# A change to a kernel

A Trainium2 kernel in raw Bass. Each change is traced through the code before it is run; then its result is given, and at the end why.

## The inputs

From the reference program:

~~~python
kernel_name = 'mk_cond_resid_d4_seqx_r2_4bebe5'
~~~

The reference program's inputs, by name, type and shape:

~~~text
x: float32 [32, 128, 2048]
cond_128: float32 [32, 128]
fside_S_0: float32 [128]
L0_cond_W0: float32 [128, 128]
L0_cond_b0: float32 [128]
L0_cond_W1: float32 [128, 128]
L0_cond_b1: float32 [128]
L0_cond_W2: float32 [128, 8]
L0_cond_b2: float32 [8]
L0_cond_weight: float32 [8, 128, 128, 1]
L0_cond_bias_k: float32 [8, 128]
L1_cond_weight: float32 [128, 32, 9]
L1_cond_c_weight: float32 [128, 128]
L2_cond_W0: float32 [128, 128]
L2_cond_b0: float32 [128]
L2_cond_W1: float32 [128, 128]
L2_cond_b1: float32 [128]
L2_cond_W2: float32 [128, 8]
L2_cond_b2: float32 [8]
L2_cond_weight: float32 [8, 128, 128, 1]
L2_cond_bias_k: float32 [8, 128]
L3_cond_W0: float32 [128, 128]
L3_cond_b0: float32 [128]
L3_cond_W1: float32 [128, 128]
L3_cond_b1: float32 [128]
L3_cond_W2: float32 [128, 8]
L3_cond_b2: float32 [8]
L3_cond_weight: float32 [8, 128, 128, 1]
L3_cond_bias_k: float32 [8, 128]
~~~

## The kernel

This version passes the check below. Parts that the changes do not touch are left out, as marked.

~~~python
from contextlib import ExitStack
import concourse.bass as bass
from concourse import mybir
F32 = mybir.dt.float32
F32R = mybir.dt.float32r
ALU = mybir.AluOpType
ACT = mybir.ActivationFunctionType
AX_X = mybir.AxisListType.X
P = 128
B = 32
L = 2048
K = 8
PH = 4
G = 4
CG = P // G
T = L // PH
TAPS = 9
SHIFTS = 3
NL = 3
OG = 16
NOG = P // OG
EARLY_MIXES = 10
DMA = 16
PAIR = 2
UNITS = B // PAIR * PH
X_LOAD, X_SPLIT, LAYER0, X1_SPLIT, CONV, X2_SPLIT, OUTPUT, STORE = 8, 7, 6, 1, 0, -5, -6, -7
FIRST, LAST = -X_LOAD, UNITS - 1 - STORE
BODY = 8
LOOP_FROM, LOOP_TO = 2 * BODY, UNITS - BODY - 1
C_C0, C_D, C_E = 0, 4, 12
COLS = 16
# ... lines 32 to 34 left out
NET_COLS = N_W2 + NL * K
class Step:
    def __init__(self, i, r):
        self.i, self.r = i, r
        self.known = isinstance(i, int)
        self.u = BODY * i + r if self.known else None
    def has(self, lead):
        return not self.known or 0 <= self.u + lead < UNITS
    def is_first(self, lead, unit=0):
        return self.known and self.u + lead == unit
    def quarter(self, lead):
        return (self.r + lead) % PH
    def side(self, lead):
        return (self.r + lead) % 2
    def pair_side(self, lead):
        return (self.r + lead) // PH % 2
    def count(self, per, lead, extra=0):
        return self.i * (BODY * per) + (per * (self.r + lead) + extra)
    def uses(self, per, lead, extra=0):
        return self.i * (BODY // 2 * per) + (per * ((self.r + lead) // 2) + extra)
    def pairs(self, per, lead, extra=0):
        return self.i * (BODY // PH * per) + (per * ((self.r + lead) // PH) + extra)
def wait(eng, semaphore, value):
    if not isinstance(value, int) or value > 0:
        eng.wait_ge(semaphore, value)
def units_of(s, lead):
    unit = s.u + lead - (UNITS - 2 * PH) if s.known else -1
    if 0 <= unit < PH:
        late = [s.u + unit, s.u + unit + 1] if unit < PH // 2 else []
        return [Step(u // BODY, u % BODY) for u in late]
    return [s] if s.has(lead) else []
def vector_takes_x2_hi(s):
    return s.known and UNITS - 2 * PH <= s.u + X2_SPLIT < UNITS - PH
def scalar_hurries(s):
    return s.known and s.u + X2_SPLIT in (UNITS - 3, UNITS - 2)
def scalar_takes_x_hi(s):
    return s.known and s.u < -LAYER0 // 2
def has_spare(s, lead):
    return s.known and s.u + lead >= UNITS - 2
def of_last_pair(s, lead):
    return s.known and s.u + lead >= UNITS - PH
def y_of_unit(s, lead, y_sb, x_sb, x1_chan):
    if not of_last_pair(s, lead):
        return y_sb[s.side(lead)]
    return (x_sb + x1_chan)[s.quarter(lead)]
def of_unit(s, lead, buffers, spares):
    return (spares if has_spare(s, lead) else buffers)[s.side(lead)]
def share(s, total, first, end):
    if not s.known or not first <= s.u < end:
        return range(0)
    return range(total * (s.u - first) // (end - first), total * (s.u + 1 - first) // (end - first))
def mixes_of(s):
    return [EARLY_MIXES + n for n in share(s, NL * NOG - EARLY_MIXES, -LAYER0, -LAYER0 // 2)]
def pairs_of(s):
    return share(s, B // PAIR, -LAYER0 // 2, 0)
def run_steps(eng, body, first=FIRST):
    for u in range(first, LOOP_FROM):
        body(Step(u // BODY, u % BODY))
    with eng.Fori(LOOP_FROM // BODY, (LOOP_TO + 1) // BODY) as i:
        for r in range(BODY):
            body(Step(i, r))
    for u in range(LOOP_TO + 1, LAST + 1):
        body(Step(u // BODY, u % BODY))
def cond_resid_kernel(nc, x, net, b2, consts, mix, bias, conv, c_weight, w3, out):
    with ExitStack() as ctx:
        def sb(name, shape, dt=F32):
            return ctx.enter_context(nc.sbuf_tensor(name, shape, dt))
        def sem(name):
            return ctx.enter_context(nc.semaphore(name))
        def two(name, shape, dt=F32):
            return [sb(f"{name}{j}", shape, dt) for j in range(2)]
# ... lines 106 to 130 left out
        eye_sb, mask_sb, fside_sb = consts_sb[:, 0:P], consts_sb[:, P:P + OG], consts_sb[:, P + OG:]
        b2_sb = sb("b2_sb", [1, NL * K])
        bias_sb = sb("bias_sb", [K, NL, P])
        att3_sb = sb("att3_sb", [P, B])
        ones_sb = sb("ones_sb", [1, B])
        hid0 = sb("hid0", [P, NL, B])
        hid1 = sb("hid1", [P, NL, B])
        lmax = sb("lmax", [B, NL])
        lsub = sb("lsub", [B, NL, K])
        lexp = sb("lexp", [B, NL, K])
        lsum = sb("lsum", [B, NL])
        linv = sb("linv", [B, NL])
        att = sb("att", [B, NL, K, OG])
        att_hi = sb("att_hi", [P, NL, B], F32R)
        att_lo = sb("att_lo", [P, NL, B])
        att_t = sb("att_t", [K, NL, B])
        def part(buf, pattern, at, size):
            return buf[:].rearrange(pattern)[:, at:at + size]
        late = (x1_poly[1], "p g b t -> p (g b t)")
        conv_f = part(*late, 0, G * SHIFTS * P).rearrange("p (g s m) -> p g s m", g=G, s=SHIFTS)
        cw_sb = part(*late, 1536, G * P).rearrange("p (g m) -> p g m", g=G)
        w3_sb = part(*late, 2048, NOG * P).rearrange("p (g m) -> p g m", g=NOG)
        bias2_rows = part(*late, 3072, NOG * P)[0:K].rearrange("p (g m) -> p g m", g=NOG)
        c2_att = ctx.enter_context(nc.sbuf_tensor("c2_att", [P, NOG, B], F32))
        def halves(hi, lo, at):
            return [b[:, at:at + B * OG].rearrange("p (b o) -> p b o", b=B) for b in (hi, lo)]
# ... lines 157 to 160 left out
        def by_og(buf):
            return part(buf, flat, 0, NOG * P).rearrange("p (g m) -> p g m", g=NOG)
        mix_f = [by_og(y_sb[0]), by_og(x2_poly[0]), by_og(x2_poly[1])]
# ... lines 164 to 166 left out
        cond_sb = net_sb[:, N_COND:N_COND + B]
        w0_sb = net_sb[:, N_W0:N_W0 + NL * P].rearrange("p (n m) -> p n m", n=NL)
        w1_sb = net_sb[:, N_W1:N_W1 + NL * P].rearrange("p (n m) -> p n m", n=NL)
        w2_sb = net_sb[:, N_W2:N_W2 + NL * K].rearrange("p (n k) -> p n k", n=NL)
        b0_sb, b1_sb = net_sb[:, N_B0:N_B0 + NL], net_sb[:, N_B1:N_B1 + NL]
        a23_all = [buf[:].rearrange("p q b t -> p (q b t)").rearrange("p (n m) -> p n m", n=B)
                   for buf in x2_chan]
        def banks(name):
            return ctx.enter_context(nc.psum_tensor(name, [P, PAIR, 512], F32))
        l0_ps = banks("l0_ps")
        cv_ps = banks("cv_ps")
        y_ps = banks("y_ps")
        mix_ps = banks("mix_ps")
        net_loaded = sem("net_loaded")
        net2_loaded = sem("net2_loaded")
        consts_loaded = sem("consts_loaded")
        mix_loaded = [sem(f"mix_loaded{n}") for n in range(NL)]
        bias_loaded = sem("bias_loaded")
# ... lines 185 to 190 left out
        ones_set = sem("ones_set")
        chain = sem("chain")
        pool_chain = sem("pool_chain")
        gelus = sem("gelus")
        logits_less_max = sem("logits_less_max")
        att_ready = sem("att_ready")
        att_split = sem("att_split")
        att3_ready = sem("att3_ready")
        att_t_ready = sem("att_t_ready")
        spread_hi = [sem(f"spread_hi{n}") for n in range(NL)]
        spread_lo = [sem(f"spread_lo{n}") for n in range(NL)]
        mix_split = [sem(f"mix_split{n}") for n in range(NL)]
        setup_pe = sem("setup_pe")
        exp_done = sem("exp_done")
        mix_made = sem("mix_made")
        mix_out = sem("mix_out")
        bias_out = sem("bias_out")
# ... lines 208 to 213 left out
        zero_consts = sem("zero_consts")
# ... lines 215 to 232 left out
        ROWS_DMA = 4 * DMA
        prep_ps = [mix_ps[:, 0, :], mix_ps[:, 1, :], cv_ps[:, 0, :], cv_ps[:, 1, :]]
        RING = len(prep_ps)
        y_banks = [y_ps, mix_ps]
        d_ps = y_ps[:, 1, 96:96 + G * B].rearrange("p (g n) -> p g n", g=G)
        c2_ps = y_ps[:, 1, 256:256 + NOG * B].rearrange("p (g n) -> p g n", g=NOG)
        c0_ps, e_ps = y_ps[:, 0, 256:256 + B], y_ps[:, 0, 256 + B:256 + 2 * B]
        att_ps = [l0_ps[:, 0, 0:B], l0_ps[:, 1, 0:B], l0_ps[:, 1, B:2 * B]]
# ... lines 241 to 252 left out
        def split_x2_hi(eng, s, op, *identity):
            rows_back(eng, s)
            to = of_unit(s, X2_SPLIT, x2_hi, x2_hi_end)
            if not has_spare(s, X2_SPLIT):
                wait(eng, y_done, s.count(2, X2_SPLIT, -2))
            op(to[:], x2_chan[s.pair_side(X2_SPLIT)][:, s.quarter(X2_SPLIT)], *identity).then_inc(
                x2_hi_last if scalar_hurries(s) else x2_hi_done, 1)
        @block.sync
        def _(sp):
            def load(s):
                wait(sp, x_lo_done, s.count(1, X_LOAD, -1))
                sp.dma_start(x_sb[s.side(X_LOAD)][:],
                             x[bass.ds(s.pairs(PAIR, X_LOAD), PAIR), :, s.quarter(X_LOAD), :].rearrange(
                                 "b c t -> c b t")).then_inc(x_loaded[s.side(X_LOAD)], DMA)
            def store(s):
                if of_last_pair(s, STORE):
                    for k in range(PAIR):
                        sp.wait_ge(y_out, s.count(2, STORE, k + 1))
                        sp.dma_start(out[s.pairs(PAIR, STORE, k), :, s.quarter(STORE), :],
                                     y_of_unit(s, STORE, y_sb, x_sb, x1_chan)[:, k, :]).then_inc(stored[s.side(STORE)], DMA)
                    return
                wait(sp, y_out, s.count(2, STORE, 2))
                sp.dma_start(out[bass.ds(s.pairs(PAIR, STORE), PAIR), :, s.quarter(STORE), :].rearrange(
                    "b c t -> c b t"), y_of_unit(s, STORE, y_sb, x_sb, x1_chan)[:]).then_inc(stored[s.side(STORE)], DMA)
            sp.dma_start(net_sb[:, :N_W1], net[:, :N_W1]).then_inc(net_loaded, DMA)
            sp.dma_start(net_sb[:, N_W1:], net[:, N_W1:]).then_inc(net2_loaded, DMA)
            sp.dma_start(b2_sb[:], b2).then_inc(net2_loaded, DMA)
            sp.dma_start(consts_sb[:], consts).then_inc(consts_loaded, DMA)
            sp.dma_start(cw_sb, c_weight).then_inc(bias_loaded, DMA)
            sp.dma_start(bias_sb[:], bias[:, :NL * P].rearrange("k (n m) -> k n m", n=NL)).then_inc(bias_loaded, DMA)
            sp.dma_start(mix_f[0], mix[:, 0]).then_inc(mix_loaded[0], DMA)
            load(Step(-1, 0))
            for n in range(1, NL):
                sp.dma_start(mix_f[n], mix[:, n]).then_inc(mix_loaded[n], DMA)
            sp.dma_start(bias2_rows, bias[:, NL * P:].rearrange("k (g m) -> k g m", g=NOG)).then_inc(e_loaded, DMA)
            sp.dma_start(w3_sb, w3).then_inc(e_loaded, DMA)
            sp.dma_start(conv_f, conv).then_inc(conv_loaded, DMA)
            def step(s):
                if s.has(X_LOAD):
                    load(s)
                if s.has(LAYER0):
                    q, j = s.quarter(LAYER0), s.side(LAYER0)
                    wait(sp, x1_out, s.count(2, LAYER0, 2))
                    for g in range(G):
                        sp.dma_start(x1_poly[s.pair_side(LAYER0)][CG * q:CG * (q + 1), g],
                                     x1_chan[j][CG * g:CG * (g + 1)]).then_inc(remap1[j], DMA)
                for t in units_of(s, STORE):
                    store(t)
                if s.has(CONV):
                    g, j = s.quarter(CONV), s.side(CONV)
                    wait(sp, x2_out, s.count(2, CONV, 2))
                    for p in range(PH):
                        sp.dma_start(x2_chan[s.pair_side(CONV)][CG * g:CG * (g + 1), p],
                                     x2_poly[j][CG * p:CG * (p + 1)]).then_inc(
                                         last_rows[p] if s.is_first(CONV, UNITS - 1) else remap2[j], DMA)
            run_steps(sp, step, FIRST + 1)
            for j in range(2):
                sp.wait_ge(stored[j], DMA * ((UNITS - PH) // 2 + PAIR * PH // 2))
        @block.tensor
        def _(pe):
            pe.wait_ge(net_loaded, DMA)
            for n in range(NL):
                pe.matmul(y_ps[:, 0, B * n:B * (n + 1)], w0_sb[:, n, :], cond_sb, start=True,
                          stop=True).then_inc(setup_pe, 1)
            pe.wait_ge(net2_loaded, 2 * DMA)
            for n in range(NL):
                pe.wait_ge(gelus, n + 1)
                pe.matmul(y_ps[:, 1, B * n:B * (n + 1)], w1_sb[:, n, :], hid0[:, n, :], start=True,
                          stop=True).then_inc(setup_pe, 1)
            logits = y_ps[0:B, 0, 128:128 + NL * K]
            pe.wait_ge(ones_set, 1)
            pe.matmul(logits, ones_sb[:], b2_sb[:], start=True, stop=False, skip_group_check=True)
            for n in range(NL):
                pe.wait_ge(gelus, NL + n + 1)
                mm = pe.matmul(logits[:, K * n:K * (n + 1)], hid1[:, n, :], w2_sb[:, n, :], start=False, stop=True,
                               skip_group_check=True)
            mm.then_inc(setup_pe, 1)
            pe.wait_ge(bias_loaded, 2 * DMA)
            for g in range(G):
                pe.matmul(d_ps[:, g, :], cw_sb[:, g, :], cond_sb, start=True,
                          stop=True)
            pe.wait_ge(consts_loaded, DMA)
            for n in range(NL):
                pe.wait_ge(att_ready, 1 if n == 0 else 2)
                pe.matmul(att_ps[n], att[:, n].rearrange("b k o -> b (k o)"), eye_sb[0:B, 0:B], start=True,
                          stop=True).then_inc(setup_pe, 1)
            for n in range(NL):
                mm = pe.matmul(l0_ps[0:K, 1, 128 + B * n:128 + B * (n + 1)], att[:, n, :, 0], eye_sb[0:B, 0:B],
                               start=True, stop=True)
            mm.then_inc(setup_pe, 1)
            def keep_clock(products):
                for _ in range(products):
                    pe.matmul(l0_ps[:, 0, 0:SHIFTS * P], conv_hi[:, 0, 0, :],
                              conv_hi[:, 0].rearrange("p s m -> p (s m)"), start=True, stop=True)
            def mixture(n):
                layer, o = n // NOG, n % NOG
                if o == 0:
                    pe.wait_ge(mix_split[layer], 2)
                    pe.wait_ge(spread_hi[layer], 1)
                wait(pe, mix_out, n + 1 - RING)
                (w_hi, w_lo), (a_hi, a_lo) = mix_parts[layer], spread[layer]
                for k, (w, a) in enumerate(((w_hi, a_hi), (w_lo, a_hi), (w_hi, a_lo))):
                    if o == 0 and k == 2:
                        pe.wait_ge(spread_lo[layer], 1)
                    mm = pe.matmul(prep_ps[n % RING], w[:, o, :], a.rearrange("p b o -> p (b o)"), start=(k == 0),
                                   stop=(k == 2))
                mm.then_inc(mix_made, 1)
            def pair_product(m):
                if m == 0:
                    pe.wait_ge(mix_out, NL * NOG)
                wait(pe, m_out, m + 1 - RING)
                for k in range(PAIR):
                    n = PAIR * m + k
                    mm = pe.matmul(prep_ps[m % RING][:, P * k:P * (k + 1)], a23_all[0][:, n, :], a23_all[1][:, n, :],
                                   start=True, stop=True)
                mm.then_inc(m_made, 1)
            for n in range(NOG):
                mixture(n)
            pe.wait_ge(att_t_ready, 1)
            pe.matmul(c0_ps, bias_sb[:, 0, :], att_t[:, 0, :], start=True, stop=True)
            pe.wait_ge(e_loaded, 2 * DMA)
            for g in range(NOG):
                mm = pe.matmul(c2_ps[:, g, :], bias2_rows[:, g, :], att_t[:, 1, :], start=True, stop=True)
            mm.then_inc(setup_pe, 1)
            for n in range(NOG, EARLY_MIXES):
                mixture(n)
            pe.wait_ge(c2_att_ready, 1)
            pe.wait_ge(bias_out, 2)
            for n in range(1, NL):
                pe.matmul(e_ps, bias_sb[:, n, :], att_t[:, n, :], start=(n == 1), stop=False)
            for g in range(NOG):
                mm = pe.matmul(e_ps, w3_sb[:, g, :], c2_att[:, g, :], start=False, stop=(g == NOG - 1))
            mm.then_inc(setup_pe, 1)
            def layer0(s):
                pe.wait_ge(x_lo_done, s.count(1, LAYER0, 1))
                if s.quarter(LAYER0) == 0:
                    pe.wait_ge(a0_split, s.pairs(2, LAYER0, 2))
                if s.is_first(LAYER0):
                    pe.wait_ge(att_split, 4)
                    pe.wait_ge(att3_ready, 1)
                    pe.wait_ge(att_t_ready, 1)
                j, m = s.side(LAYER0), s.pair_side(LAYER0)
                for k in range(PAIR):
                    wait(pe, x1_out, s.count(2, LAYER0, k - 1))
                    for n, (w, a) in enumerate(((a0_hi, x_hi), (a0_lo, x_hi), (a0_hi, x_lo))):
                        mm = pe.matmul(l0_ps[:, k, 0:T], w[m][:, k, :], a[j][:, k, :], start=(n == 0), stop=(n == 2))
                    mm.then_inc(l0_done, 1)
            def convolve(s):
                pe.wait_ge(x1_lo_done, s.count(1, CONV, 1))
# ... lines 402 to 415 left out
            def output(s):
# ... lines 417 to 423 left out
                for k in range(PAIR):
# ... lines 425 to 427 left out
                    for n, (w, a) in enumerate(((m_hi, hi), (m_lo, hi), (m_hi, lo))):
                        mm = pe.matmul(ps[:, k, 0:T], w[m][:, k, :], a[:, k, :], start=(n == 0), stop=(n == 2))
                    mm.then_inc(y_done, 1)
            def step(s):
                if s.has(LAYER0):
                    layer0(s)
                if s.has(CONV):
                    convolve(s)
                for t in units_of(s, OUTPUT):
                    if t.is_first(OUTPUT, UNITS - PH):
                        keep_clock(10)
                    output(t)
                for n in mixes_of(s):
                    mixture(n)
                for m in pairs_of(s):
                    pair_product(m)
            run_steps(pe, step)
        @block.scalar
        def _(act):
            for layer, (bias, to) in enumerate(((b0_sb, hid0), (b1_sb, hid1))):
                act.wait_ge(setup_pe, NL * (layer + 1))
                for n in range(NL):
                    nc.scalar.activation(to[:, n, :], y_ps[:, layer, B * n:B * (n + 1)], ACT.Gelu,
                                         bias=bias[:, n:n + 1]).then_inc(gelus, 1)
            act.wait_ge(logits_less_max, 1)
            nc.scalar.activation(lexp[:], lsub[:], ACT.Exp).then_inc(exp_done, 1)
            def split_x_hi(s):
                j = s.side(X_SPLIT)
                act.wait_ge(x_loaded[j], s.uses(DMA, X_SPLIT, DMA))
                wait(act, l0_done, s.count(2, X_SPLIT, -2))
                nc.scalar.activation(x_hi[j][:], x_sb[j][:], ACT.Identity).then_inc(x_hi_done, 1)
            split_x_hi(Step(-1, BODY - X_SPLIT))
            for n in range(1, NL):
                act.wait_ge(mix_loaded[n], DMA)
                nc.scalar.activation(mix_parts[n][0], mix_f[n], ACT.Identity).then_inc(mix_split[n], 1)
            def evacuate_y(s):
                c = cur[s.pair_side(0)]
                y = y_of_unit(s, OUTPUT, y_sb, x_sb, x1_chan)
                if not of_last_pair(s, OUTPUT):
                    wait(act, stored[s.side(OUTPUT)], s.uses(DMA, OUTPUT))
                for k in range(PAIR):
                    act.wait_ge(y_done, s.count(2, OUTPUT, k + 1))
                    col = C_E + PAIR * (((s.r % PH) + OUTPUT) // PH + 2) + k
                    nc.scalar.activation(y[:, k, :], y_banks[s.side(OUTPUT)][:, k, 0:T], ACT.Identity,
                                         bias=c[:, col:col + 1]).then_inc(y_out, 1)
            def step(s):
                c = cur[s.pair_side(0)]
                if scalar_takes_x_hi(s) and s.has(X_SPLIT) and not s.is_first(X_SPLIT):
                    split_x_hi(s)
                if s.known and s.u < -LAYER0:
                    return
                if s.r % PH == 0 or s.is_first(LAYER0):
                    act.wait_ge(cur_set, s.pairs(3, 0, 3 * 3))
                if s.has(LAYER0):
                    j = s.side(LAYER0)
                    wait(act, remap1[j], s.uses(ROWS_DMA, LAYER0))
                    if s.quarter(LAYER0) == 0:
                        wait(act, x1_lo_done, s.count(1, LAYER0, -PH))
                    if s.is_first(LAYER0, PH):
                        act.wait_ge(conv_split, 2)
                        act.wait_ge(mix_made, NL * NOG)
                    for k in range(PAIR):
                        act.wait_ge(l0_done, s.count(2, LAYER0, k + 1))
                        col = C_C0 + PAIR * (((s.r % PH) + LAYER0) // PH - 1) + k
                        nc.scalar.activation(x1_chan[j][:, k, :], l0_ps[:, k, 0:T], ACT.Identity,
                                             bias=c[:, col:col + 1]).then_inc(x1_out, 1)
                if s.is_first(X2_SPLIT, UNITS - PH):
                    for u in (s.u + 1, s.u + 2):
                        split_x2_hi(act, Step(u // BODY, u % BODY), nc.scalar.activation, ACT.Identity)
                elif s.has(X2_SPLIT) and not vector_takes_x2_hi(s) and not of_last_pair(s, X2_SPLIT):
                    split_x2_hi(act, s, nc.scalar.activation, ACT.Identity)
                if s.has(CONV):
                    j = s.side(CONV)
                    wait(act, remap2[j], s.uses(ROWS_DMA, CONV))
                    if s.quarter(CONV) == 0:
                        wait(act, x2_lo_done, s.count(1, CONV, -PH))
                    if s.is_first(CONV):
                        act.wait_ge(m_made, B // PAIR)
                    for k in range(PAIR):
                        act.wait_ge(conv_done, s.count(2, CONV, k + 1))
                        col = C_D + G * k + s.quarter(CONV)
                        nc.scalar.activation(x2_poly[j][:, k, :], cv_ps[:, k, 0:T], ACT.Identity,
                                             bias=c[:, col:col + 1]).then_inc(x2_out, 1)
                for t in units_of(s, OUTPUT):
                    if t.u != s.u:
                        act.wait_ge(cur_set, t.pairs(3, 0, 3 * 3))
                    evacuate_y(t)
                for m in pairs_of(s):
                    act.wait_ge(m_made, m + 1)
                    nc.scalar.activation(m_all[:, PAIR * m:PAIR * (m + 1), :].rearrange("p n m -> p (n m)"),
                                         prep_ps[m % RING][:, 0:PAIR * P], ACT.Identity).then_inc(m_out, 1)
            run_steps(act, step)
        @block.gpsimd
        def _(pool):
# ... lines 522 to 525 left out
            def spread_part(layer, half):
                src = (att_hi[:].bitcast(F32), att_lo[:])[half][:, layer, :]
                nc.gpsimd.tensor_tensor(spread[layer][half], src.unsqueeze(2).to_broadcast([P, B, OG]),
                                        mask_sb.unsqueeze(1).to_broadcast([P, B, OG]),
                                        ALU.mult).then_inc((spread_hi, spread_lo)[half][layer], 1)
            def set_cur(s):
                to = cur[s.pair_side(0)]
                base = s.pairs(PAIR, 0)
                for table, col, ahead, width, per in ((c0_all, C_C0, PAIR, 2 * PAIR, 1), (d_all, C_D, 0, PAIR, G),
                                                      (e_all, C_E, -2 * PAIR, 2 * PAIR, 1)):
                    lo, hi = 0, width
                    if s.known:
                        lo, hi = max(0, -(base + ahead)), min(width, B - (base + ahead))
                    if lo >= hi:
                        nc.gpsimd.memset(to[:, col:col + 1], 0.0).then_inc(cur_set, 1)
                        continue
                    src = table[:, bass.ds(base + (ahead + lo), hi - lo)]
                    dst = to[:, col + per * lo:col + per * hi]
                    if per > 1:
                        dst = dst.rearrange("p (n g) -> p n g", g=per)
                    nc.gpsimd.tensor_copy(dst, src).then_inc(cur_set, 1)
            def split_mix_lo(n):
                pool.wait_ge(mix_loaded[n], DMA)
                pool.wait_ge(mix_split[n], 1)
                nc.gpsimd.tensor_tensor(mix_parts[n][1], mix_f[n], mix_parts[n][0].bitcast(F32),
                                        ALU.subtract).then_inc(mix_split[n], 1)
            split_mix_lo(0)
            pool.wait_ge(consts_loaded, DMA)
            pool.wait_ge(att_split, 2)
            spread_part(0, 1)
            pool.wait_ge(att_split, 4)
            for n in range(1, NL):
                if n == NL - 1:
                    pool.wait_ge(mix_made, NOG)
                spread_part(n, 0)
                spread_part(n, 1)
                if n == NL - 1:
                    pool.wait_ge(zero_consts, 3)
                    pool.wait_ge(bias_out, 2)
                    set_cur(Step(-1, 0))
                split_mix_lo(n)
            def step(s):
                if s.is_first(X_SPLIT):
                    pool.wait_ge(conv_loaded, DMA)
                    nc.gpsimd.tensor_tensor(conv_f[:, :, 1, :], conv_f[:, :, 1, :],
                                            eye_sb.unsqueeze(1).to_broadcast([P, G, P]), ALU.add).then_inc(pool_chain, 1)
                    pool.wait_ge(pool_chain, 1)
                    nc.gpsimd.tensor_copy(conv_hi[:], conv_f).then_inc(conv_split, 1)
                    pool.wait_ge(conv_split, 1)
                    nc.gpsimd.tensor_tensor(conv_lo[:], conv_f, conv_hi[:].bitcast(F32),
                                            ALU.subtract).then_inc(conv_split, 1)
                    pool.wait_ge(mix_made, NL * NOG)
                    for j in range(2):
                        for buf in (x1_hi[j], x1_lo[j]):
                            nc.gpsimd.memset(buf[:, :, 0:T + 2:T + 1].bitcast(F32), 0.0).then_inc(zero_cols, 1)
                if s.r % PH:
                    return
                if s.is_first(0):
                    pool.wait_ge(e_out, 1)
                ahead = Step(s.i, s.r + PH) if not s.known else Step((s.u + PH) // BODY, (s.u + PH) % BODY)
                if s.known and s.u + PH > LAST:
                    return
                if not s.known:
                    pool.wait_ge(x1_out, s.count(2, LAYER0, 0))
                    pool.wait_ge(x2_out, s.count(2, CONV, 0))
                    pool.wait_ge(y_out, s.count(2, OUTPUT, 0))
                else:
                    for done, lead in ((x1_out, LAYER0), (x2_out, CONV), (y_out, OUTPUT)):
                        wait(pool, done, 2 * min(s.u + lead, UNITS))
                set_cur(ahead)
            run_steps(pool, step, -BODY)
        @block.vector
        def _(dve):
            steps = [0]
            def after(ins):
                steps[0] += 1
                ins.then_inc(chain, 1)
                dve.wait_ge(chain, steps[0])
            def mix_evacuate(n):
                layer, o = n // NOG, n % NOG
                to = a0_all if layer == 0 else a23_all[layer - 1]
                dve.wait_ge(mix_made, n + 1)
                nc.vector.tensor_tensor(to[:, :, OG * o:OG * (o + 1)],
                                        prep_ps[n % RING].rearrange("p (b o) -> p b o", b=B),
                                        eye_sb[:, OG * o:OG * (o + 1)].unsqueeze(1).to_broadcast([P, B, OG]),
                                        ALU.add).then_inc(mix_out, 1)
            def split_x(s):
                j = s.side(X_SPLIT)
                dve.wait_ge(x_loaded[j], s.uses(DMA, X_SPLIT, DMA))
                wait(dve, l0_done, s.count(2, X_SPLIT, -2))
                if not scalar_takes_x_hi(s):
                    nc.vector.tensor_copy(x_hi[j][:], x_sb[j][:]).then_inc(x_hi_done, 1)
                dve.wait_ge(x_hi_done, s.count(1, X_SPLIT, 1))
                nc.vector.tensor_tensor(x_lo[j][:], x_sb[j][:], x_hi[j][:].bitcast(F32),
                                        ALU.subtract).then_inc(x_lo_done, 1)
            def split_weights(s, lead, every, hi, lo, done, reader):
                m = s.pair_side(lead)
                src = every[:, bass.ds(s.pairs(PAIR, lead), PAIR), :]
                wait(dve, reader, s.count(2, lead, -2 * PH))
                nc.vector.tensor_scalar(hi[m][:], src, 1.0, None, ALU.mult).then_inc(done, 1)
                dve.wait_ge(done, s.pairs(2, lead, 1))
                nc.vector.tensor_tensor(lo[m][:], src, hi[m][:].bitcast(F32), ALU.subtract).then_inc(done, 1)
            def split_x2_lo(s):
                m, p = s.pair_side(X2_SPLIT), s.quarter(X2_SPLIT)
                if p == 0:
                    if s.is_first(X2_SPLIT):
                        dve.wait_ge(m_out, B // PAIR)
                    split_weights(s, X2_SPLIT, m_all, m_hi, m_lo, m_split, y_done)
                rows_back(dve, s)
                hi, lo = of_unit(s, X2_SPLIT, x2_hi, x2_hi_end), of_unit(s, X2_SPLIT, x2_lo, x2_lo_end)
                if of_last_pair(s, X2_SPLIT):
                    if scalar_hurries(s):
                        dve.wait_ge(x2_hi_last, s.u + X2_SPLIT - (UNITS - PH))
                    if not has_spare(s, X2_SPLIT):
                        dve.wait_ge(y_done, s.count(2, X2_SPLIT, -2))
                    for k in range(PAIR):
                        if not scalar_hurries(s):
                            after(nc.vector.tensor_copy(hi[:, k, :], x2_chan[m][:, p, k]))
                        nc.vector.tensor_tensor(lo[:, k, :], x2_chan[m][:, p, k], hi[:, k, :].bitcast(F32),
                                                ALU.subtract).then_inc(x2_lo_last, 1)
                    return
                if vector_takes_x2_hi(s):
                    split_x2_hi(dve, s, nc.vector.tensor_copy)
                dve.wait_ge(x2_hi_done, s.count(1, X2_SPLIT, 1))
                wait(dve, y_done, s.count(2, X2_SPLIT, -2))
                nc.vector.tensor_tensor(lo[:], x2_chan[m][:, p], hi[:].bitcast(F32),
                                        ALU.subtract).then_inc(x2_lo_done, 1)
            def step(s):
                if s.has(X1_SPLIT):
                    j, m, g = s.side(X1_SPLIT), s.pair_side(X1_SPLIT), s.quarter(X1_SPLIT)
                    if g == 0:
                        for h in range(2):
                            dve.wait_ge(remap1[h], s.uses(ROWS_DMA, X1_SPLIT, 2 * ROWS_DMA))
                    wait(dve, conv_done, s.count(2, X1_SPLIT, -2))
                    nc.vector.tensor_copy(x1_hi[j][:, :, 1:T + 1], x1_poly[m][:, g]).then_inc(x1_hi_done, 1)
                    dve.wait_ge(x1_hi_done, s.count(1, X1_SPLIT, 1))
                    nc.vector.tensor_tensor(x1_lo[j][:, :, 1:T + 1], x1_poly[m][:, g],
                                            x1_hi[j][:, :, 1:T + 1].bitcast(F32), ALU.subtract).then_inc(x1_lo_done, 1)
                if s.has(X_SPLIT) and not s.is_first(X_SPLIT):
                    split_x(s)
                    if s.quarter(X_SPLIT) == 0:
                        split_weights(s, X_SPLIT, a0_all, a0_hi, a0_lo, a0_split, l0_done)
                for t in units_of(s, X2_SPLIT):
                    split_x2_lo(t)
                for n in mixes_of(s):
                    mix_evacuate(n)
            dve.wait_ge(mix_loaded[0], DMA)
            nc.vector.tensor_copy(mix_parts[0][0], mix_f[0]).then_inc(mix_split[0], 1)
            dve.wait_ge(setup_pe, 2 * NL + 1)
            logits = y_ps[0:B, 0, 128:128 + NL * K].rearrange("b (n k) -> b n k", n=NL)
            after(nc.vector.tensor_reduce(lmax[:], logits, AX_X, ALU.max))
            nc.vector.tensor_tensor(lsub[:], logits, lmax[:].unsqueeze(2).to_broadcast([B, NL, K]),
                                    ALU.subtract).then_inc(logits_less_max, 1)
            dve.wait_ge(exp_done, 1)
            after(nc.vector.tensor_reduce(lsum[:], lexp[:], AX_X, ALU.add))
            after(nc.vector.reciprocal(linv[:], lsum[:]))
            for part_of in (slice(0, 1), slice(1, NL)):
                size = part_of.stop - part_of.start
                nc.vector.tensor_tensor(att[:, part_of],
                                        lexp[:, part_of].unsqueeze(3).to_broadcast([B, size, K, OG]),
                                        linv[:, part_of].unsqueeze(2).unsqueeze(3).to_broadcast([B, size, K, OG]),
                                        ALU.mult).then_inc(att_ready, 1)
            def split_att(src, part_of, done):
                nc.vector.tensor_copy(att_hi[:, part_of], src).then_inc(att_split, 1)
                dve.wait_ge(att_split, done + 1)
                nc.vector.tensor_tensor(att_lo[:, part_of], src, att_hi[:, part_of].bitcast(F32),
                                        ALU.subtract).then_inc(att_split, 1)
            dve.wait_ge(consts_loaded, DMA)
            dve.wait_ge(setup_pe, 2 * NL + 2)
            split_att(att_ps[0], 0, 0)
            nc.vector.tensor_tensor(spread[0][0], att_hi[:, 0, :].bitcast(F32).unsqueeze(2).to_broadcast([P, B, OG]),
                                    mask_sb.unsqueeze(1).to_broadcast([P, B, OG]), ALU.mult).then_inc(spread_hi[0], 1)
            dve.wait_ge(setup_pe, 2 * NL + 5)
            nc.vector.tensor_copy(att3_sb[:], att_ps[2]).then_inc(att3_ready, 1)
            split_att(l0_ps[:, 1, 0:2 * B].rearrange("p (n b) -> p n b", b=B), slice(1, NL), 2)
            nc.vector.tensor_copy(att_t[:], l0_ps[0:K, 1, 128:128 + NL * B].rearrange("k (n b) -> k n b",
                                                                                      n=NL)).then_inc(att_t_ready, 1)
            split_x(Step(-1, BODY - X_SPLIT))
            for n in range(NOG):
                mix_evacuate(n)
            dve.wait_ge(mix_out, NOG)
            split_weights(Step(-1, BODY - X_SPLIT), X_SPLIT, a0_all, a0_hi, a0_lo, a0_split, l0_done)
            dve.wait_ge(setup_pe, 2 * NL + 6)
            nc.vector.tensor_copy(c0_all[:, 0:B], c0_ps).then_inc(bias_out, 1)
            nc.vector.tensor_tensor(d_all[:].rearrange("p n g -> p g n"), d_ps,
                                    fside_sb.unsqueeze(2).to_broadcast([P, G, B]), ALU.add).then_inc(bias_out, 1)
            dve.wait_ge(att3_ready, 1)
            nc.vector.tensor_tensor(c2_att[:], c2_ps, att3_sb[:].unsqueeze(1).to_broadcast([P, NOG, B]),
                                    ALU.mult).then_inc(c2_att_ready, 1)
            for n in range(NOG, EARLY_MIXES):
                mix_evacuate(n)
            dve.wait_ge(setup_pe, 2 * NL + 7)
            nc.vector.tensor_copy(e_all[:], e_ps).then_inc(e_out, 1)
            run_steps(dve, step, -X_SPLIT)
_INS = ["x", "net", "b2", "consts", "mix", "bias", "conv", "c_weight", "w3"]
def kernel(**inputs):
# ... lines 722 to 726 left out
    def stack(name, axis):
        return np.stack([a[f"{n}_cond_{name}"] for n in layers], axis=axis)
# ... lines 729 to 736 left out
    def by_phase(m):
        m = m.reshape(m.shape[0], G, 1, CG)
        return np.broadcast_to(m, (m.shape[0], G, PH, CG)).reshape(m.shape[0], G, P)
    def by_columns(m):
        return m.reshape(K, NOG, OG, P).transpose(0, 2, 1, 3).reshape(K * OG, NOG, P)
    w = [a[f"{n}_cond_weight"][..., 0] for n in layers]
    laid = {
# ... lines 744 to 747 left out
        "consts": np.concatenate([np.eye(P, dtype=np.float32), np.tile(np.eye(OG, dtype=np.float32), (K, 1)),
# ... lines 749 to 758 left out
    for name in _INS:
        v = np.ascontiguousarray(laid[name])
        arrays[f"in_{name}_dram"] = v
        args.append(nc.dram_tensor(f"in_{name}_dram", v.shape, mybir.dt.from_np(v.dtype), kind="ExternalInput").ap())
    args.append(nc.dram_tensor("out_dram", (B, P, PH, T), F32, kind="ExternalOutput").ap())
# ... lines 764 to 767 left out
~~~

## The check

Each version is built for the chip and then run in the instruction-level simulator with its race detector on. The run must end, and the outputs must be finite and agree with the reference within bounds. A version can fail by a data race, a semaphore race, a deadlock, NaN or inf, wrong values, a read of memory that it has not written, or a refusal by the build. The simulator fills memory that was never written with NaN and refuses most reads of bytes that still belong to an earlier tile.

## Change 1, to the kernel above

~~~diff
--- before.py
+++ after.py
@@ -19,6 +19,7 @@
 NL = 3
 OG = 16
 NOG = P // OG
+NETS = (range(0, 1), range(1, NL))
 EARLY_MIXES = 10
 DMA = 16
 PAIR = 2
@@ -191,7 +192,13 @@
         ones_set = sem("ones_set")
         chain = sem("chain")
         pool_chain = sem("pool_chain")
-        gelus = sem("gelus")
+        h_made = [sem(f"h{n}_made") for n in range(2)]
+        gelus = [sem(f"gelus{n}") for n in range(2)]
+        logits_made = sem("logits_made")
+        att_made = sem("att_made")
+        att_t_made = sem("att_t_made")
+        c_made = sem("c_made")
+        e_made = sem("e_made")
         logits_less_max = sem("logits_less_max")
         att_ready = sem("att_ready")
         att_split = sem("att_split")
@@ -200,7 +207,6 @@
         spread_hi = [sem(f"spread_hi{n}") for n in range(NL)]
         spread_lo = [sem(f"spread_lo{n}") for n in range(NL)]
         mix_split = [sem(f"mix_split{n}") for n in range(NL)]
-        setup_pe = sem("setup_pe")
         exp_done = sem("exp_done")
         mix_made = sem("mix_made")
         mix_out = sem("mix_out")
@@ -234,6 +240,9 @@
         prep_ps = [mix_ps[:, 0, :], mix_ps[:, 1, :], cv_ps[:, 0, :], cv_ps[:, 1, :]]
         RING = len(prep_ps)
         y_banks = [y_ps, mix_ps]
+        h_ps = [[cv_ps[:, h, 0:B]] + [y_ps[:, h, B * n:B * (n + 1)] for n in range(NL - 1)] for h in range(2)]
+        logits_ps = [mix_ps[0:B, 0, 0:K].rearrange("b (n k) -> b n k", k=K),
+                     y_ps[0:B, 0, 128:128 + (NL - 1) * K].rearrange("b (n k) -> b n k", k=K)]
         d_ps = y_ps[:, 1, 96:96 + G * B].rearrange("p (g n) -> p g n", g=G)
         c2_ps = y_ps[:, 1, 256:256 + NOG * B].rearrange("p (g n) -> p g n", g=NOG)
         c0_ps, e_ps = y_ps[:, 0, 256:256 + B], y_ps[:, 0, 256 + B:256 + 2 * B]
@@ -278,9 +287,9 @@
             sp.dma_start(net_sb[:, N_W1:], net[:, N_W1:]).then_inc(net2_loaded, DMA)
             sp.dma_start(b2_sb[:], b2).then_inc(net2_loaded, DMA)
             sp.dma_start(consts_sb[:], consts).then_inc(consts_loaded, DMA)
+            sp.dma_start(mix_f[0], mix[:, 0]).then_inc(mix_loaded[0], DMA)
             sp.dma_start(cw_sb, c_weight).then_inc(bias_loaded, DMA)
             sp.dma_start(bias_sb[:], bias[:, :NL * P].rearrange("k (n m) -> k n m", n=NL)).then_inc(bias_loaded, DMA)
-            sp.dma_start(mix_f[0], mix[:, 0]).then_inc(mix_loaded[0], DMA)
             load(Step(-1, 0))
             for n in range(1, NL):
                 sp.dma_start(mix_f[n], mix[:, n]).then_inc(mix_loaded[n], DMA)
@@ -310,36 +319,35 @@
                 sp.wait_ge(stored[j], DMA * ((UNITS - PH) // 2 + PAIR * PH // 2))
         @block.tensor
         def _(pe):
-            pe.wait_ge(net_loaded, DMA)
-            for n in range(NL):
-                pe.matmul(y_ps[:, 0, B * n:B * (n + 1)], w0_sb[:, n, :], cond_sb, start=True,
-                          stop=True).then_inc(setup_pe, 1)
-            pe.wait_ge(net2_loaded, 2 * DMA)
-            for n in range(NL):
-                pe.wait_ge(gelus, n + 1)
-                pe.matmul(y_ps[:, 1, B * n:B * (n + 1)], w1_sb[:, n, :], hid0[:, n, :], start=True,
-                          stop=True).then_inc(setup_pe, 1)
-            logits = y_ps[0:B, 0, 128:128 + NL * K]
-            pe.wait_ge(ones_set, 1)
-            pe.matmul(logits, ones_sb[:], b2_sb[:], start=True, stop=False, skip_group_check=True)
-            for n in range(NL):
-                pe.wait_ge(gelus, NL + n + 1)
-                mm = pe.matmul(logits[:, K * n:K * (n + 1)], hid1[:, n, :], w2_sb[:, n, :], start=False, stop=True,
-                               skip_group_check=True)
-            mm.then_inc(setup_pe, 1)
-            pe.wait_ge(bias_loaded, 2 * DMA)
-            for g in range(G):
-                pe.matmul(d_ps[:, g, :], cw_sb[:, g, :], cond_sb, start=True,
-                          stop=True)
-            pe.wait_ge(consts_loaded, DMA)
-            for n in range(NL):
-                pe.wait_ge(att_ready, 1 if n == 0 else 2)
-                pe.matmul(att_ps[n], att[:, n].rearrange("b k o -> b (k o)"), eye_sb[0:B, 0:B], start=True,
-                          stop=True).then_inc(setup_pe, 1)
-            for n in range(NL):
-                mm = pe.matmul(l0_ps[0:K, 1, 128 + B * n:128 + B * (n + 1)], att[:, n, :, 0], eye_sb[0:B, 0:B],
-                               start=True, stop=True)
-            mm.then_inc(setup_pe, 1)
+            def hidden(layer, nets):
+                pe.wait_ge(net2_loaded if layer else net_loaded, 2 * DMA if layer else DMA)
+                for n in nets:
+                    if layer:
+                        pe.wait_ge(gelus[0], n + 1)
+                    w, a = (w1_sb[:, n, :], hid0[:, n, :]) if layer else (w0_sb[:, n, :], cond_sb)
+                    pe.matmul(h_ps[layer][n], w, a, start=True, stop=True).then_inc(h_made[layer], 1)
+            def logits(part):
+                nets = NETS[part]
+                ps = logits_ps[part]
+                pe.wait_ge(ones_set, 1)
+                pe.matmul(ps.rearrange("b n k -> b (n k)"), ones_sb[:], b2_sb[:, K * nets.start:K * nets.stop],
+                          start=True, stop=False, skip_group_check=True)
+                for n in nets:
+                    pe.wait_ge(gelus[1], n + 1)
+                    mm = pe.matmul(ps[:, n - nets.start, :], hid1[:, n, :], w2_sb[:, n, :], start=False, stop=True,
+                                   skip_group_check=True)
+                mm.then_inc(logits_made, 1)
+            def attention(part):
+                pe.wait_ge(consts_loaded, DMA)
+                pe.wait_ge(att_ready, part + 1)
+                for n in NETS[part]:
+                    mm = pe.matmul(att_ps[n], att[:, n].rearrange("b k o -> b (k o)"), eye_sb[0:B, 0:B], start=True,
+                                   stop=True)
+                mm.then_inc(att_made, 1)
+            def bias_d(groups):
+                pe.wait_ge(bias_loaded, 2 * DMA)
+                for g in groups:
+                    pe.matmul(d_ps[:, g, :], cw_sb[:, g, :], cond_sb, start=True, stop=True)
             def keep_clock(products):
                 for _ in range(products):
                     pe.matmul(l0_ps[:, 0, 0:SHIFTS * P], conv_hi[:, 0, 0, :],
@@ -366,14 +374,31 @@
                     mm = pe.matmul(prep_ps[m % RING][:, P * k:P * (k + 1)], a23_all[0][:, n, :], a23_all[1][:, n, :],
                                    start=True, stop=True)
                 mm.then_inc(m_made, 1)
-            for n in range(NOG):
+            hidden(0, NETS[0])
+            hidden(0, NETS[1])
+            hidden(1, NETS[0])
+            logits(0)
+            attention(0)
+            bias_d(range(0, G // 2))
+            hidden(1, NETS[1])
+            mixture(0)
+            logits(1)
+            for n in range(1, 3):
                 mixture(n)
+            attention(1)
+            for n in range(NL):
+                mm = pe.matmul(l0_ps[0:K, 1, 128 + B * n:128 + B * (n + 1)], att[:, n, :, 0], eye_sb[0:B, 0:B],
+                               start=True, stop=True)
+            mm.then_inc(att_t_made, 1)
+            for n in range(3, NOG):
+                mixture(n)
+            bias_d(range(G // 2, G))
             pe.wait_ge(att_t_ready, 1)
             pe.matmul(c0_ps, bias_sb[:, 0, :], att_t[:, 0, :], start=True, stop=True)
             pe.wait_ge(e_loaded, 2 * DMA)
             for g in range(NOG):
                 mm = pe.matmul(c2_ps[:, g, :], bias2_rows[:, g, :], att_t[:, 1, :], start=True, stop=True)
-            mm.then_inc(setup_pe, 1)
+            mm.then_inc(c_made, 1)
             for n in range(NOG, EARLY_MIXES):
                 mixture(n)
             pe.wait_ge(c2_att_ready, 1)
@@ -382,7 +407,7 @@
                 pe.matmul(e_ps, bias_sb[:, n, :], att_t[:, n, :], start=(n == 1), stop=False)
             for g in range(NOG):
                 mm = pe.matmul(e_ps, w3_sb[:, g, :], c2_att[:, g, :], start=False, stop=(g == NOG - 1))
-            mm.then_inc(setup_pe, 1)
+            mm.then_inc(e_made, 1)
             def layer0(s):
                 pe.wait_ge(x_lo_done, s.count(1, LAYER0, 1))
                 if s.quarter(LAYER0) == 0:
@@ -444,20 +469,23 @@
             run_steps(pe, step)
         @block.scalar
         def _(act):
-            for layer, (bias, to) in enumerate(((b0_sb, hid0), (b1_sb, hid1))):
-                act.wait_ge(setup_pe, NL * (layer + 1))
-                for n in range(NL):
-                    nc.scalar.activation(to[:, n, :], y_ps[:, layer, B * n:B * (n + 1)], ACT.Gelu,
-                                         bias=bias[:, n:n + 1]).then_inc(gelus, 1)
-            act.wait_ge(logits_less_max, 1)
-            nc.scalar.activation(lexp[:], lsub[:], ACT.Exp).then_inc(exp_done, 1)
+            for part, nets in enumerate(NETS):
+                for layer, (bias, to) in enumerate(((b0_sb, hid0), (b1_sb, hid1))):
+                    act.wait_ge(h_made[layer], nets.stop)
+                    for n in nets:
+                        nc.scalar.activation(to[:, n, :], h_ps[layer][n], ACT.Gelu,
+                                             bias=bias[:, n:n + 1]).then_inc(gelus[layer], 1)
+                act.wait_ge(logits_less_max, part + 1)
+                nc.scalar.activation(lexp[:, nets.start:nets.stop], lsub[:, nets.start:nets.stop],
+                                     ACT.Exp).then_inc(exp_done, 1)
             def split_x_hi(s):
                 j = s.side(X_SPLIT)
                 act.wait_ge(x_loaded[j], s.uses(DMA, X_SPLIT, DMA))
                 wait(act, l0_done, s.count(2, X_SPLIT, -2))
                 nc.scalar.activation(x_hi[j][:], x_sb[j][:], ACT.Identity).then_inc(x_hi_done, 1)
-            split_x_hi(Step(-1, BODY - X_SPLIT))
             for n in range(1, NL):
+                if n == NL - 1:
+                    split_x_hi(Step(-1, BODY - X_SPLIT))
                 act.wait_ge(mix_loaded[n], DMA)
                 nc.scalar.activation(mix_parts[n][0], mix_f[n], ACT.Identity).then_inc(mix_split[n], 1)
             def evacuate_y(s):
@@ -553,17 +581,17 @@
             pool.wait_ge(consts_loaded, DMA)
             pool.wait_ge(att_split, 2)
             spread_part(0, 1)
+            split_mix_lo(1)
             pool.wait_ge(att_split, 4)
-            for n in range(1, NL):
-                if n == NL - 1:
-                    pool.wait_ge(mix_made, NOG)
-                spread_part(n, 0)
-                spread_part(n, 1)
-                if n == NL - 1:
-                    pool.wait_ge(zero_consts, 3)
-                    pool.wait_ge(bias_out, 2)
-                    set_cur(Step(-1, 0))
-                split_mix_lo(n)
+            spread_part(1, 0)
+            spread_part(1, 1)
+            split_mix_lo(2)
+            pool.wait_ge(zero_consts, 3)
+            pool.wait_ge(bias_out, 2)
+            set_cur(Step(-1, 0))
+            pool.wait_ge(mix_made, NOG)
+            spread_part(2, 0)
+            spread_part(2, 1)
             def step(s):
                 if s.is_first(X_SPLIT):
                     pool.wait_ge(conv_loaded, DMA)
@@ -669,43 +697,54 @@
                     split_x2_lo(t)
                 for n in mixes_of(s):
                     mix_evacuate(n)
+            def less_maximum(part):
+                nets = slice(NETS[part].start, NETS[part].stop)
+                dve.wait_ge(logits_made, part + 1)
+                after(nc.vector.tensor_reduce(lmax[:, nets], logits_ps[part], AX_X, ALU.max))
+                nc.vector.tensor_tensor(lsub[:, nets], logits_ps[part],
+                                        lmax[:, nets].unsqueeze(2).to_broadcast([B, len(NETS[part]), K]),
+                                        ALU.subtract).then_inc(logits_less_max, 1)
+            def normalise(part):
+                nets = slice(NETS[part].start, NETS[part].stop)
+                shape = [B, len(NETS[part]), K, OG]
+                dve.wait_ge(exp_done, part + 1)
+                after(nc.vector.tensor_reduce(lsum[:, nets], lexp[:, nets], AX_X, ALU.add))
+                after(nc.vector.reciprocal(linv[:, nets], lsum[:, nets]))
+                nc.vector.tensor_tensor(att[:, nets], lexp[:, nets].unsqueeze(3).to_broadcast(shape),
+                                        linv[:, nets].unsqueeze(2).unsqueeze(3).to_broadcast(shape),
+                                        ALU.mult).then_inc(att_ready, 1)
+            def split_att(part, src, nets):
+                dve.wait_ge(att_made, part + 1)
+                nc.vector.tensor_copy(att_hi[:, nets], src).then_inc(att_split, 1)
+                dve.wait_ge(att_split, 2 * part + 1)
+                nc.vector.tensor_tensor(att_lo[:, nets], src, att_hi[:, nets].bitcast(F32),
+                                        ALU.subtract).then_inc(att_split, 1)
+            less_maximum(0)
             dve.wait_ge(mix_loaded[0], DMA)
             nc.vector.tensor_copy(mix_parts[0][0], mix_f[0]).then_inc(mix_split[0], 1)
-            dve.wait_ge(setup_pe, 2 * NL + 1)
-            logits = y_ps[0:B, 0, 128:128 + NL * K].rearrange("b (n k) -> b n k", n=NL)
-            after(nc.vector.tensor_reduce(lmax[:], logits, AX_X, ALU.max))
-            nc.vector.tensor_tensor(lsub[:], logits, lmax[:].unsqueeze(2).to_broadcast([B, NL, K]),
-                                    ALU.subtract).then_inc(logits_less_max, 1)
-            dve.wait_ge(exp_done, 1)
-            after(nc.vector.tensor_reduce(lsum[:], lexp[:], AX_X, ALU.add))
-            after(nc.vector.reciprocal(linv[:], lsum[:]))
-            for part_of in (slice(0, 1), slice(1, NL)):
-                size = part_of.stop - part_of.start
-                nc.vector.tensor_tensor(att[:, part_of],
-                                        lexp[:, part_of].unsqueeze(3).to_broadcast([B, size, K, OG]),
-                                        linv[:, part_of].unsqueeze(2).unsqueeze(3).to_broadcast([B, size, K, OG]),
-                                        ALU.mult).then_inc(att_ready, 1)
-            def split_att(src, part_of, done):
-                nc.vector.tensor_copy(att_hi[:, part_of], src).then_inc(att_split, 1)
-                dve.wait_ge(att_split, done + 1)
-                nc.vector.tensor_tensor(att_lo[:, part_of], src, att_hi[:, part_of].bitcast(F32),
-                                        ALU.subtract).then_inc(att_split, 1)
+            normalise(0)
+            split_att(0, att_ps[0], 0)
             dve.wait_ge(consts_loaded, DMA)
-            dve.wait_ge(setup_pe, 2 * NL + 2)
-            split_att(att_ps[0], 0, 0)
             nc.vector.tensor_tensor(spread[0][0], att_hi[:, 0, :].bitcast(F32).unsqueeze(2).to_broadcast([P, B, OG]),
                                     mask_sb.unsqueeze(1).to_broadcast([P, B, OG]), ALU.mult).then_inc(spread_hi[0], 1)
-            dve.wait_ge(setup_pe, 2 * NL + 5)
+            mix_evacuate(0)
+            less_maximum(1)
+            mix_evacuate(1)
+            normalise(1)
+            for n in range(2, 3):
+                mix_evacuate(n)
+            split_att(1, l0_ps[:, 1, 0:2 * B].rearrange("p (n b) -> p n b", b=B), slice(1, NL))
             nc.vector.tensor_copy(att3_sb[:], att_ps[2]).then_inc(att3_ready, 1)
-            split_att(l0_ps[:, 1, 0:2 * B].rearrange("p (n b) -> p n b", b=B), slice(1, NL), 2)
+            dve.wait_ge(att_t_made, 1)
             nc.vector.tensor_copy(att_t[:], l0_ps[0:K, 1, 128:128 + NL * B].rearrange("k (n b) -> k n b",
                                                                                       n=NL)).then_inc(att_t_ready, 1)
-            split_x(Step(-1, BODY - X_SPLIT))
-            for n in range(NOG):
+            for n in range(3, NOG):
                 mix_evacuate(n)
+                if n == NOG // 2:
+                    split_x(Step(-1, BODY - X_SPLIT))
             dve.wait_ge(mix_out, NOG)
             split_weights(Step(-1, BODY - X_SPLIT), X_SPLIT, a0_all, a0_hi, a0_lo, a0_split, l0_done)
-            dve.wait_ge(setup_pe, 2 * NL + 6)
+            dve.wait_ge(c_made, 1)
             nc.vector.tensor_copy(c0_all[:, 0:B], c0_ps).then_inc(bias_out, 1)
             nc.vector.tensor_tensor(d_all[:].rearrange("p n g -> p g n"), d_ps,
                                     fside_sb.unsqueeze(2).to_broadcast([P, G, B]), ALU.add).then_inc(bias_out, 1)
@@ -714,7 +753,7 @@
                                     ALU.mult).then_inc(c2_att_ready, 1)
             for n in range(NOG, EARLY_MIXES):
                 mix_evacuate(n)
-            dve.wait_ge(setup_pe, 2 * NL + 7)
+            dve.wait_ge(e_made, 1)
             nc.vector.tensor_copy(e_all[:], e_ps).then_inc(e_out, 1)
             run_steps(dve, step, -X_SPLIT)
 _INS = ["x", "net", "b2", "consts", "mix", "bias", "conv", "c_weight", "w3"]
~~~

### Trace

1. The diff, hunk by hunk.
 - `NETS` splits the three nets into range(0,1) and range(1,3).
 - Semaphores: `setup_pe` goes. `h_made[2]`, `gelus[2]`, `logits_made`, `att_made`, `att_t_made`, `c_made` and `e_made` come.
 - `h_ps`: net 0 in `cv_ps` bank h, columns 0:32; nets 1 and 2 in `y_ps` bank h, columns 0:64. `logits_ps`: part 0 in `mix_ps` bank 0, part 1 in `y_ps` bank 0 at 128:144.
 - Sync: `mix_f[0]` loads before `cw_sb` and `bias_sb`.
 - Tensor: setup becomes `hidden`, `logits`, `attention` and `bias_d`, interleaved with `mixture`.
 - Scalar: gelus and exp run per part; `split_x_hi` moves between mix halves 1 and 2.
 - GpSimd: `split_mix_lo(1)`, `split_mix_lo(2)` and `set_cur` move ahead of the wait on `mix_made`.
 - Vector: softmax per part, `split_att` on `att_made`, `att_t_made` just before the `att_t` copy, and `mix_evacuate` and `split_x` interleaved.

2. Hidden layer 0. The tensor queue writes cv bank 0 (h_made[0]=1), then y bank 0 twice (2, 3). Scalar part 0 waits `h_made[0]` ≥ 1 and reads cv bank 0 while y bank 0 is written: different banks. `hidden(1, NETS[0])` waits `gelus[0]` ≥ 1 and writes cv bank 1. Scalar part 1 waits `nets.stop` = 3 before touching y bank 0, so both writes have finished by then.

3. Hidden layer 1, nets 1 and 2. Does a matmul into y bank 1 meet a gelu read of the same bank? The scalar gelus of layer 0 read y bank 0, and its layer 1 reads wait for `h_made[1]` ≥ 3, after both writes. `bias_d(range(0, 2))` also writes y bank 1, earlier on the same queue. No meeting.

4. Logits. `logits(0)` writes 8 columns of mix bank 0 with start=True, then accumulates after `gelus[1]` ≥ 1. For part 1 the bias product goes to y bank 0 with no gelu wait of its own. Are layer 0 reads of y bank 0 still open? `hidden(1, NETS[1])` at n=2 already waited `gelus[0]` ≥ 3, so all are done. The start clears has_written bits over y bank 0 only, and the two later products land on the columns just set.

5. `mixture(0)` reuses mix bank 0. Its last logits reader is the `lsub` subtract. `attention(0)` waited `att_ready` ≥ 1, which follows exp_done 1, which follows `logits_less_max` 1. So the reads are over. `mixture(2)` in cv bank 0 follows `gelus[0]`; `mixture(3)` in cv bank 1 follows `gelus[1]` ≥ 1.

6. Deadlock? Tensor at `mixture(0)` needs `mix_split[0]` = 2 and `spread_hi[0]`, `spread_lo[0]`. Vector issues the first split before `normalise(0)`, and GpSimd runs `split_mix_lo(0)` and `spread_part(0, 1)` on att_split 2. GpSimd then blocks in `split_mix_lo(1)` until scalar finishes exp part 1, which needs `logits(1)` and `less_maximum(1)`, behind `mixture(0)` and `mix_evacuate(0)`; neither needs GpSimd again. `set_cur` needs bias_out 2, reached after `mixture` 0..7 and `c_made`, which need layer 0 spreads only. `mixture(8)` and `mixture(9)` need spread 1, made before that. No cycle appears in the printed lines.

7. GpSimd `split_mix_lo(2)` now precedes `mix_made` ≥ 8. Where `mix_parts` lie is left out, so an alias cannot be judged.

8. Attention part 1. The removed wait was `dve.wait_ge(setup_pe, 2 * NL + 5)` = 11. The old count: 3 hidden, 3 hidden, 1 logits, 3 attention = 10, and the eleventh is the `att_t` group's increment. So formerly vector read l0 bank 1 only after the `att_t` products had finished. Now `attention(1)` writes `att_ps[1]` and `att_ps[2]` (l0 bank 1, columns 0:64) and raises `att_made` to 2. The very next tensor instructions, with no wait, are `pe.matmul(l0_ps[0:K, 1, 128 + B * n:128 + B * (n + 1)], ...)` for n = 0, 1, 2: l0 bank 1, partitions 0:8, columns 128:224.

9. What does vector do meanwhile? After `mix_evacuate(2)`, `split_att(1, l0_ps[:, 1, 0:2 * B]...)` waits only `att_made` ≥ 2, then `tensor_copy` reads l0 bank 1 on all 128 partitions; the subtract reads it again, and `att3_sb` copies `att_ps[2]` from it. `dve.wait_ge(att_t_made, 1)` stands after all three. Could another semaphore order them? On tensor, no wait lies between `attention(1)` and the `att_t` products, and `att_ready` 2 came before. On vector, `mix_out` and `att_split` come from vector itself. Nothing orders them.

10. Columns differ (0:64 against 128:224); is that enough? The Trainium skill's PSUM page says that a TensorE write and a VectorE read in one bank × quadrant collide even on disjoint columns. Both touch bank 1, partitions 0–31. Part 0 is free of this, since `att_ps[0]` has l0 bank 0 to itself.

11. Remaining places. `bias_d(range(2, 4))` in y bank 1 follows `gelus[1]` ≥ 3. `c0_ps` in y bank 0 follows the part 1 logits reads through `att_ready` 2. Vector reads c0 and d after `c_made`, which follows every `d_ps` write; `e_ps` still waits bias_out 2 and `c2_att_ready`. Each of the new counters is raised by one engine in order. In scalar, `split_x_hi` before mix half 2 still precedes vector's wait on `x_hi_done`.

12. Weighing: no deadlock or stale value was found. The unordered pair on l0 bank 1, three matmul writes against vector reads released by the instruction just ahead of them, comes up during setup and lies in one bank and quadrant. The forecast is a race reported as a PSUM bank conflict; the doubt is whether accesses to disjoint columns are judged by bank.

Verdict before the run: it fails with a data race (chance of passing: 14 in 100).

### Result

The version failed with a data race.

~~~text
PsumBankConflict: PSUM bank conflict (core 0): DVE READ(l0_ps) and the earlier PE WRITE(l0_ps) both use PSUM bank 1, partitions 0-31, and nothing orders them: the earlier instruction is PE instruction #28 and engine DVE is only synchronized with PE instructions through #25.
Prior Instruction I-712 :  PE Matmult out=[dt.float32@l0_ps_set+704:[[1024, 8], [1, 32]]] in=[dt.float32@consts_sb_set:[[148, 32], [1, 32]], dt.float32@att_set+256:[[384, 32], [16, 8]]] start_tensor_calc=True stop_tensor_calc=True tile_size=(32, 32) tile_position=(0, 0)  update:S[att_t_made]++1
Current Instruction I-3233 : DVE TensorCopy wait:S[att_made]>=2 out=[dt.float32r@att_hi_set+32:[[96, 128], [1, 64]]] in=[dt.float32@l0_ps_set+512:[[1024, 128], [1, 64]]]  update:S[att_split]++1
~~~

## Trying a fix

Steps 8 to 10 found it: PE #28 is the last `att_t` product, and `att_made` >= 2 covers PE only through #25. The bank 1 reads start with I-3233, so `att_t_made` >= 1 must precede them; moving that one wait suffices.

~~~diff
--- before.py
+++ after.py
@@ -734,7 +734,7 @@
             for n in range(2, 3):
                 mix_evacuate(n)
+            dve.wait_ge(att_t_made, 1)
             split_att(1, l0_ps[:, 1, 0:2 * B].rearrange("p (n b) -> p n b", b=B), slice(1, NL))
             nc.vector.tensor_copy(att3_sb[:], att_ps[2]).then_inc(att3_ready, 1)
-            dve.wait_ge(att_t_made, 1)
             nc.vector.tensor_copy(att_t[:], l0_ps[0:K, 1, 128:128 + NL * B].rearrange("k (n b) -> k n b",
                                                                                       n=NL)).then_inc(att_t_ready, 1)
~~~

The wait now stands before all four bank 1 readers, and `layer0` still waits for them before it writes there. The `att_t` products need only `att_ready` 2, which Vector raised earlier, so no cycle arises and no count changes. The remaining risk is a fault hidden so far, above all an alias in the left-out `mix_parts` or `spread` lines now that `split_mix_lo(2)` runs before `mix_made` reaches 8. That risk looks modest. Chance of passing: 84 in 100.

The patched version passed the check.

In the passing run no unordered pair was reported, and the feared alias and deadlock did not show; the patched version was not run on a chip. The patch cures the fault and gives up the overlap of the `att_t` products with the split. No like place shows. "need only `att_ready` 2" is false: on their queue `consts_loaded` and the waits of `mixture(0)`, among others, also precede them. The conclusion stands: Vector has passed `consts_loaded` and, in `mix_evacuate(2)`, `mix_made` >= 3 before the moved wait, so no cycle arises.

## Why change 1 failed

In the first kernel `dve.wait_ge(setup_pe, 2 * NL + 5)`, a value of 11, stood before the same reads, and the eleventh increment was that of the transposed products. One wait on the last product orders all three, since matmuls complete in program order.

The deciding rule is on the Trainium skill's PSUM page: two engines may not use one bank × quadrant at once. The page measured such collisions at disjoint columns as `PSUM_COLLISION` with wrong read data, so a run on a chip would be at risk of that whenever the accesses overlap; this kernel on a chip is not run.

The trace in hindsight. The forecast before the first run was right. Steps 8 and 9 decided it, and step 10 supplied the bank × quadrant rule. The message settles the doubt in step 12: disjoint columns are judged by bank.

Step 1 has one slip: it says that `split_mix_lo(1)` moves ahead of the wait on `mix_made`. In the first kernel it already stood ahead of that wait, at n = 1 of the loop; the change moves it ahead of `pool.wait_ge(att_split, 4)`. Only `split_mix_lo(2)` and `set_cur` pass the wait on `mix_made`. The verdict does not rest on this.

Step 7 left an alias open on left-out lines; the patched version keeps that order and passed.

To carry over. When one shared counter is split into several, work out which instructions the old threshold covered, and check that each new wait still covers every TensorE write in the PSUM bank and quadrant about to be read, other columns included, unless that write is itself ordered after the read.
